# A change to a kernel

A Trainium2 kernel in raw Bass. Each change is traced through the code before it is run; then its result is given, and at the end why.

## The inputs

From the reference program:

~~~python
kernel_name = 'mk_macaron_d1_jaxref_r8_32adeb'
_drawn_inputs = setup_inputs
def setup_inputs(seed: int=0):
    np.random.seed(seed)
    _w = jnp.asarray
    def _L0_attn_setup():
        import jax, jax.numpy as jnp
        import numpy as np
        D_MODEL = 128
        NUM_HEADS = 16
        D_K = D_MODEL // NUM_HEADS
        MAX_SEQ_LEN = 512
        THETA = 10000.0
        def _rope_tables(seq_len):
            pos = jnp.arange(seq_len, dtype=jnp.float32)
            pair = jnp.arange(D_K // 2, dtype=jnp.float32)
            rates = THETA ** (-(2.0 * pair) / D_K)
            angles = pos[:, None] * rates[None, :]
            return (jnp.cos(angles), jnp.sin(angles))
        def _apply_rope(x, cos, sin):
            x_even = x[..., 0::2]
            x_odd = x[..., 1::2]
            r_even = x_even * cos - x_odd * sin
            r_odd = x_even * sin + x_odd * cos
            out = jnp.stack([r_even, r_odd], axis=-1)
            return out.reshape(x.shape)
        key = jax.random.key(seed)
        ks = jax.random.split(key, 5)
        x = jax.random.normal(ks[0], (1, 512, D_MODEL), dtype=jnp.float32)
        Wq = jax.random.truncated_normal(ks[1], -2.0, 2.0, (D_MODEL, D_MODEL), dtype=jnp.float32) * D_MODEL ** (-0.5)
        Wk = jax.random.truncated_normal(ks[2], -2.0, 2.0, (D_MODEL, D_MODEL), dtype=jnp.float32) * D_MODEL ** (-0.5)
        Wv = jax.random.truncated_normal(ks[3], -2.0, 2.0, (D_MODEL, D_MODEL), dtype=jnp.float32) * D_MODEL ** (-0.5)
        Wo = jax.random.truncated_normal(ks[4], -2.0, 2.0, (D_MODEL, D_MODEL), dtype=jnp.float32) * D_MODEL ** (-0.5)
        return {'x': x, 'Wq': Wq, 'Wk': Wk, 'Wv': Wv, 'Wo': Wo}
    _L0_attn_in = _L0_attn_setup()
    def _L0_ffn_setup():
        import jax, jax.numpy as jnp
        import numpy as np
        TOP_K = 2
        key = jax.random.key(seed)
        ks = jax.random.split(key, 6)
        B, L, D, E, F = (2, 256, 128, 8, 512)
        x = jax.random.normal(ks[0], (B, L, D), dtype=jnp.float32)
        Wg = jax.random.normal(ks[1], (D, E), dtype=jnp.float32) * D ** (-0.5)
        W1 = jax.random.normal(ks[2], (E, D, F), dtype=jnp.float32) * D ** (-0.5)
        b1 = jnp.zeros((E, F), dtype=jnp.float32)
        W2 = jax.random.normal(ks[3], (E, F, D), dtype=jnp.float32) * F ** (-0.5)
        b2 = jnp.zeros((E, D), dtype=jnp.float32)
        return {'x': x, 'Wg': Wg, 'W1': W1, 'b1': b1, 'W2': W2, 'b2': b2}
    _L0_ffn_in = _L0_ffn_setup()
    _d = {'L0_attn_x': _L0_attn_in['x'], 'L0_attn_Wq': _L0_attn_in['Wq'], 'L0_attn_Wk': _L0_attn_in['Wk'], 'L0_attn_Wv': _L0_attn_in['Wv'], 'L0_attn_Wo': _L0_attn_in['Wo'], 'L0_ffn_Wg': _L0_ffn_in['Wg'], 'L0_ffn_W1': _L0_ffn_in['W1'], 'L0_ffn_b1': _L0_ffn_in['b1'], 'L0_ffn_W2': _L0_ffn_in['W2'], 'L0_ffn_b2': _L0_ffn_in['b2']}
    _x0 = _d['L0_attn_x']
    _d['L0_attn_x'] = jax.random.normal(jax.random.fold_in(jax.random.key(seed), 1), (16, 256, 128), dtype=_x0.dtype)
    del _x0
    return _d
def setup_inputs(seed=0):
    import zlib
    import numpy as np
    out = dict(_drawn_inputs(seed))
    spreads = {'L0_ffn_b1': (0.0, 0.1), 'L0_ffn_b2': (0.0, 0.1)}
    factors = {}
    for name, (base, spread) in spreads.items():
        noise = np.random.default_rng([zlib.crc32(name.encode()), seed]).standard_normal(out[name].shape)
        drawn = base * np.exp(spread * noise) if base else spread * noise
        out[name] = jnp.asarray(drawn.astype(out[name].dtype))
    for name, factor in factors.items():
        out[name] = (out[name] * factor).astype(out[name].dtype)
    return out
~~~

## The kernel

This version passes the check below. Parts that the changes do not touch are left out, as marked.

~~~python
from contextlib import ExitStack
import numpy as np
import concourse.bass as bass
from concourse import mybir
F32, F16, BF16 = mybir.dt.float32, mybir.dt.float16, mybir.dt.bfloat16
I32, U32 = mybir.dt.int32, mybir.dt.uint32
ALU, ACT, AX = mybir.AluOpType, mybir.ActivationFunctionType, mybir.AxisListType
Offset = bass.IndirectOffsetOnAxis
P = 128
EPS = 1e-5
TOPK = 2
TILE = 256
SUB = TILE // P
SAT = 16.635532
BIG = 1e30
CH = 8
def later(j, n):
    return not isinstance(j, int) or j >= n
class Steps:
    def __init__(self, eng, sem):
        self.eng, self.sem, self.base, self.n = eng, sem, 0, 0
    def did(self, ins):
        self.n += 1
        ins.then_inc(self.sem, 1)
    def wait(self):
        self.eng.wait_ge(self.sem, self.base + self.n)
# ... lines 27 to 32 left out
def macaron(nc, x_in, Wq, Wk, Wv, Wo, Wg, W1, b1, W2, b2, rope_c, rope_s, out, parts=("f0", "at", "f1")):
    B, L, D = x_in.shape
    E, _, F = W1.shape
    N = B * L
    NT = N // P
    NC = NT // CH
    FT = F // P
    KT = TOPK * NT
    EB = (E - 1).bit_length()
    NJ = TOPK * N // TILE + E - 1
    NJ += -NJ % 3
    NR = NJ // 3
    NS = NJ * SUB
    H, DK = 16, D // 16
    HW = 32
    G = 4
# ... lines 49 to 54 left out
    with ctx:
        def sb(name, shape, dt):
            return ctx.enter_context(nc.sbuf_tensor(name, shape, dt))
        def sem(name):
            return ctx.enter_context(nc.semaphore(name))
        xn_table = nc.dram_tensor("xn_table", [N, 2 * D], F16, kind="Internal").ap()
        y_table = nc.dram_tensor("y_table", [TOPK * N + NS * P, D], F32, kind="Internal").ap()
        bank = [ctx.enter_context(nc.psum_tensor(f"bank{i}", [P, 512], F32)) for i in range(8)]
        x = sb("x", [P, NT, D], F32)
        stats = sb("stats", [P, 2 * CH, 6], F32)
        mean = sb("mean", [P, 2 * CH], F32)
        rstd = sb("rstd", [P, 2 * CH], F32)
        ln_w = sb("ln_w", [P, 4, 2 * CH], F32)
        warm = sb("warm", [1, 8], F32)
        xf = sb("xf", [P, CH, D], F32)
        ident = sb("ident", [P, P], F32)
        ident_h = sb("ident_h", [P, P], F16)
        ident_b = sb("ident_b", [P, P], BF16)
        below = sb("below", [P, P], F16)
        ones_h = sb("ones_h", [P, P], F16)
# ... lines 75 to 77 left out
        pow_i = sb("pow_i", [P, KT], I32)
        pow_c = sb("pow_c", [P, KT], F32)
        small = sb("small", [P, 8], F32)
        rank_c = sb("rank_c", [P, E], F32)
        slot_c = sb("slot_c", [P, NS], F32)
        tile_lo = sb("tile_lo", [1, NJ], F32)
        w1_hl = sb("w1_hl", [P, 2, E * F], F16)
        w2_hl = sb("w2_hl", [P, 2, E * F], F16)
        wg_f = sb("wg_f", [P, E], F32)
        wg_hl = sb("wg_hl", [P, 2, E], F16)
        b1_rows = sb("b1_rows", [E * FT, P], F32)
# ... lines 89 to 95 stand in the diff
        top = sb("top", [P, TOPK, NT], F32)
        cmx = sb("cmx", [P, NT], F32)
        oh = sb("oh", [P, TOPK, NT, E], F32)
        member = sb("member", [P, NT, E], F16)
        tot = sb("tot", [P, E, NT], F32)
        cum = sb("cum", [P, E, NT], F32)
        before = sb("before", [P, E], F32)
        cnt = sb("cnt", [P, E], F32)
        cnt_i = sb("cnt_i", [P, E], I32)
        cnt_j = sb("cnt_j", [P, E], I32)
        ends = sb("ends", [P, E], F32)
        off = sb("off", [P, E], F32)
        pos = sb("pos", [P, TOPK, NT], F32)
        pos_i = sb("pos_i", [P, KT], I32)
        half_i = sb("half_i", [P, 2, KT], I32)
        half = sb("half", [P, 2, KT], BF16)
# ... lines 112 to 118 stand in the diff
        zero_h = sb("zero_h", [P, P], BF16)
        pos_u = sb("pos_u", [P, NT, TOPK], U32)
        rows_i = sb("rows_i", [P, NS], U32)
        past = sb("past", [1, NJ, E], F32)
        exp_f = sb("exp_f", [1, NJ + 2], F32)
        code_f = sb("code_f", [1, NR], F32)
        code = sb("code", [1, NR], I32)
        xs = sb("xs", [P, 3, SUB, 2 * D], F16)
        xT = sb("xT", [P, 3, 2, TILE], F16)
        hid = sb("hid", [P, 3, FT, TILE], F32)
        hid_hl = sb("hid_hl", [P, 3, 2, FT, TILE], F16)
# ... lines 130 to 137 left out
        y_cur = sb("y_cur", [P, 2, 2 * TOPK], U32)
        yg = sb("yg", [P, 2, 2, TOPK, D], F32)
        stats2 = sb("stats2", [P, 2, 4, 6], F32)
        ln_s = sb("ln_s", [P, 4, 4], F32)
        mean_s = sb("mean_s", [P, 2, 4], F32)
        rstd_s = sb("rstd_s", [P, 2, 4], F32)
# ... lines 144 to 151 left out
        q_s = sb("q_s", [P, 2, 2, H, HW], F16)
        k_s = sb("k_s", [P, 2, H, HW], F16)
# ... lines 154 to 156 left out
        den = sb("den", [P, 2, 4, G], F32)
        att = sb("att", [P, 2, G, 4, DK], F32)
        attT = sb("attT", [P, L], F32)
        s_x = sem("s_x")
        s_wa = sem("s_wa"); s_wt = sem("s_wt"); s_wtc = sem("s_wtc"); s_aconst = sem("s_aconst"); s_vz = sem("s_vz")
        at = {n: sem(f"at_{n}") for n in (
            "var", "sd", "xa", "xaT", "xaTc", "qkv", "vtmp", "vext", "rot", "hi", "lo", "qkT", "qkTc", "S", "max",
            "qmT", "qmTc", "ST", "exp", "PV", "Oc", "OT", "att", "attT", "attTc", "wo", "xadd", "cur", "yg0", "yg1", "stats", "dev")}
# ... lines 165 to 171 stand in the diff
        s_pool = sem("s_pool"); s_steps = sem("s_steps")
        s_out = sem("s_out")
        def ffn_sems(k):
            one = ("norm", "high", "split", "tab", "tr", "trc", "lgt", "member", "count", "top", "gate", "slots", "lo",
                   "hi", "inv", "idx", "rows_in", "xT", "hmm", "gelu", "hs", "ymm", "y", "comb", "cur")
            f = {name: sem(f"f{k}_{name}") for name in one}
            f["got"] = [sem(f"f{k}_got{u}") for u in range(3)]
            f["put"] = [sem(f"f{k}_put{u}") for u in range(3)]
            f["yc"] = [sem(f"f{k}_yc{u}") for u in range(2 * NC)] if k else None
# ... lines 181 to 183 left out
        def wait(eng, name, value):
            if not isinstance(value, int) or value > 0:
                eng.wait_ge(at[name], value)
        def sequences(eng, turn, st=None, per=0):
            def at_b(b):
                turn(b, b % 2, lambda k: 0 <= b + k < B, lambda k: (b + k) // 2)
            for b in range(-4, 4):
                at_b(b)
            rounds = (B - 8) // 2
            with eng.Fori(0, rounds) as i:
# ... lines 194 to 214 left out
        def deviation(eng, st, st6, work, mean_out, rstd_out, n, settle=None):
            def c(k):
                return small[:, k:k + 1].broadcast_to([P, n])
            def tt(out_ap, a, b_ap, op, hold=True):
                ins = eng.tensor_tensor(out_ap, a, b_ap, op)
                if hold:
                    st.did(ins)
                    st.wait()
                return ins
            w = work
            even, odd = st6[:, :, 1], st6[:, :, 4]
            tt(w[0], even, odd, ALU.add, False)
            tt(w[1], even, odd, ALU.subtract, False)
            tt(w[2], st6[:, :, 2], st6[:, :, 5], ALU.add)
            tt(mean_out, w[0], c(HALF), ALU.mult, False)
            tt(w[3], w[1], w[1], ALU.mult)
            tt(w[1], w[3], c(QUARTER), ALU.mult)
            tt(w[3], w[1], w[2], ALU.add)
            tt(w[1], w[3], c(PER_D), ALU.mult)
            tt(w[2], w[1], c(EPS_K), ALU.add)
            if settle is None:
                tt(w[0], w[2].bitcast(I32), c(MINUS), ALU.mult, False)
                tt(w[3], w[2], c(MINUS), ALU.mult)
                tt(rstd_out.bitcast(I32), w[0], c(MAGIC), ALU.add)
            else:
                settle()
                st.did(eng.tensor_copy(w[0], w[2].bitcast(I32)))
                tt(w[3], w[2], c(MINUS), ALU.mult)
                tt(w[1], w[0], c(MINUS), ALU.mult)
                tt(w[0], w[1], c(MAGIC), ALU.add)
                settle()
                st.did(eng.tensor_copy(rstd_out.bitcast(I32), w[0]))
                st.wait()
            for k in range(3):
                tt(w[0], rstd_out, rstd_out, ALU.mult)
                tt(w[1], w[0], w[3], ALU.mult)
                tt(w[2], w[1], c(THREE), ALU.add)
                ins = tt(rstd_out, rstd_out, w[2], ALU.mult, k < 2)
            return ins
# ... lines 254 to 257 left out
        def _(sp):
            for c in range(NC):
                sp.dma_start(x[:, c * CH:(c + 1) * CH, :],
                             x_rows[c * CH * P:(c + 1) * CH * P, :].rearrange("(t p) d -> p t d", p=P)).then_inc(s_xc[c], 16)
            sp.dma_start(wg_f[:, :], Wg).then_inc(s_small, 16)
            sp.dma_start(b1_rows[:, :], b1.rearrange("e (t p) -> (e t) p", p=P)).then_inc(s_small, 16)
            sp.dma_start(b2_r[:, :], b2.rearrange("(o e) d -> o (e d)", o=1).broadcast_to([P, E * D])).then_inc(s_small, 16)
            for n, w in enumerate((Wq, Wk, Wv, Wo)):
                sp.dma_start(w_rows[:, n, :], w).then_inc(s_wa, 16)
# ... lines 267 to 281 stand in the diff
                f = ffns[k]
                with sp.Fori(0, NC) as c:
                    sp.wait_ge(f["split"], (c + 1) * (CH // 2 if k else 1))
                    sp.dma_start(xn_table.rearrange("(c t p) w -> c p t w", p=P, t=CH)[bass.ds(c, 1)].rearrange("c p t w -> p (c t) w"),
                                 xn_hl[:, bass.ds(c * CH, CH), :, :].rearrange("p t h d -> p t (h d)")).then_inc(f["tab"], 16)
                if k == 0:
                    def leave(j, u):
                        sp.wait_ge(f["y"], j + 1)
                        sp.dma_start(y_table.rearrange("(j s p) d -> j p s d", p=P, s=SUB)[bass.ds(j, 1)].rearrange("j p s d -> p (j s) d"),
                                     ys[:, u, :, :]).then_inc(f["put"][u], 16)
                    with sp.Fori(0, NR) as i:
# ... lines 293 to 295 left out
                for u in range(3):
                    sp.wait_ge(f["put"][u], 32 * NR)
                yt = y_table[0:TOPK * N, :].rearrange("(k c t p) d -> k c p t d", k=TOPK, t=CH // 2, p=P)
                for c in range(2 * NC):
                    for kk in range(TOPK):
                        sp.dma_start(yc(c)[:, kk, :, :], yt[kk, c]).then_inc(f["yc"][c], 16)
            def store(k):
                if k is None:
                    sp.wait_ge(at["xadd"], B)
                    sp.dma_start(out_rows.rearrange("(t p) d -> p t d", p=P), x[:, :, :]).then_inc(s_out, 16)
                    sp.wait_ge(s_out, 16)
                    return
                f = ffns[k]
                with sp.Fori(0, 2 * NC) as c:
                    sp.wait_ge(f["comb"], c + 1)
                    sp.dma_start(out_rows.rearrange("(c t p) d -> c p t d", p=P, t=CH // 2)[bass.ds(c, 1)].rearrange("c p t d -> p (c t) d"),
                                 x[:, bass.ds(c * (CH // 2), CH // 2), :]).then_inc(s_out, 16)
                sp.wait_ge(s_out, 16 * 2 * NC)
# ... lines 314 to 320 left out
        def _(pool):
# ... lines 322 to 330 left out
            for m in (ident, ident_h, ident_b):
# ... lines 332 to 338 left out
            pool.iota(pow_i[:, :], pattern=[[1, KT]], base=127 - 6, channel_multiplier=0)
            pool.iota(rank_c[:, :], pattern=[[-1, E]], base=E, channel_multiplier=0, **iota)
            pool.iota(slot_c[:, :], pattern=[[P, NS]], base=TOPK * N, channel_multiplier=1, **iota)
            pool.iota(tile_lo[:, :], pattern=[[TILE, NJ]], base=0, channel_multiplier=0, **iota).then_inc(s_const, 1)
# ... lines 343 to 346 left out
            st.did(pool.memset(v_ext[:, :, :, :, :], 0.0))
            st.wait()
            pool.affine_select(out=mask_qk[:, :, :], in_=mask_qk[:, :, :], compare_op=ALU.is_ge, fill=-1e9, base=0,
                               pattern=[[0, 4], [-1, P]], channel_multiplier=1)
            pool.affine_select(out=mask_kq[:, :, :], in_=mask_kq[:, :, :], compare_op=ALU.is_ge, fill=-1e9, base=0,
                               pattern=[[0, 4], [1, P]], channel_multiplier=-1)
            pool.memset(k_s[:, :, :, 3 * DK], 1.0)
            pool.memset(v_ext[:, :, :, :, DK], 1.0).then_inc(s_aconst, 1)
# ... lines 355 to 369 stand in the diff
            def attention():
# ... lines 371 to 393 stand in the diff
                        settle(b)
                        pool.tensor_copy(v_ext[:, par, :, :, 0:DK],
                                         v_tmp[:, :, :].rearrange("p t (h d) -> p t h d", d=DK)).then_inc(at["vext"], 1)
                for u in range(3):
                    pool.wait_ge(ffns[0]["put"][u], 16 * NR)
                sequences(pool, turn, st, DEV_STEPS_P)
            def ffn(k):
                f = ffns[k]
                with pool.Fori(0, KT // 8) as i:
                    runs = oh_hi[:, bass.ds(i * 8, 8), :]
                    pool.wait_ge(f["lo"], i + 1)
                    pool.tensor_tensor(runs, runs, pow_c[:, bass.ds(i * 8, 8)].unsqueeze(2).broadcast_to([P, 8, NS]),
                                       ALU.mult).then_inc(f["hi"], 1)
                pool.wait_ge(f["idx"], 1)
                pool.wait_ge(f["tab"], 16 * NC)
                def pick(j, u):
                    pool.tensor_copy(cur[:, u, :, :].rearrange("p a b -> p (a b)"),
                                     idx[:, bass.ds(j, 1), :, :].rearrange("p j a b -> p (j a b)")).then_inc(f["cur"], 1)
                def gather(j, u):
                    pool.wait_ge(f["tab"], 16 * NC)
                    settle(j)
                    for h in range(SUB):
                        pool.indirect_dma_start(out=xs[:, u, h, :], out_offset=None, in_=xn_table,
                                                in_offset=Offset(ap=cur[:, u, 0, h:h + 1], axis=0)).then_inc(f["got"][u], 16)
                def scatter(j, u):
                    pool.wait_ge(f["y"], j - 5)
                    settle(j)
                    for h in range(SUB):
                        pool.indirect_dma_start(out=y_table, out_offset=Offset(ap=cur[:, u, 1, h:h + 1], axis=0),
                                                in_=ys[:, u, h, :], in_offset=None).then_inc(f["put"][u], 16)
                pick(0, 0)
                for j in range(3):
                    if j < 2:
                        pick(j + 1, j + 1)
                    pool.wait_ge(f["cur"], j + 1)
                    gather(j, j)
                def step(i, u):
# ... lines 431 to 436 left out
                    pool.wait_ge(f["cur"], j + 1)
# ... lines 438 to 445 left out
                for j in range(NJ, NJ + 6 if k > 0 else NJ):
                    i, u = divmod(j, 3)
                    pool.wait_ge(f["got"][u], 32 * NR)
                    pool.wait_ge(f["put"][u], 32 * (i - 2))
                    pick(j, u)
                    pool.wait_ge(f["cur"], j + 1)
# ... lines 452 to 458 left out
        def _(pe):
            pe.wait_ge(s_const, 1)
            pe.wait_ge(s_small, 48)
            pe.transpose(bank[5][:, 0:E * FT], b1_rows[:, :], ident[0:E * FT, 0:E * FT]).then_inc(s_b1, 1)
            def h16(b):
                return bank[b][:, :].bitcast(F16)
            def attention():
                pe.wait_ge(s_wa, 16 * 6)
                pe.wait_ge(s_b1, 2)
# ... lines 468 to 472 left out
                def job_s(b, par, n):
# ... lines 474 to 476 left out
                    dst = bank[n % 2]
# ... lines 478 to 490 left out
                def job_st(b, par, n):
# ... lines 492 to 494 left out
                    dst = bank[2 + n % 2]
# ... lines 496 to 521 left out
                def turn(b, par, has, pair):
                    scores, maxima, front, back = has(0), has(1), has(2), has(-1)
                    if back:
                        pe.wait_ge(at["Oc"], 4 * b)
                        wait(pe, "qkTc", 2 * (b + 2) if not isinstance(b, int) or b + 1 < B else 2 * B)
# ... lines 527 to 530 left out
                    for n in range(12):
# ... lines 532 to 547 left out
                        if back and n == 2:
                            pe.wait_ge(at["att"], b)
                            wait(pe, "xaTc", b + 3 if front else B)
# ... lines 551 to 569 left out
                    if front:
                        for t in range(2):
                            pe.wait_ge(at["lo"], 2 * (b + 2) + t + 1)
                            for g in range(G):
                                c = slice(4 * g, 4 * g + 4)
                                pe.transpose(h16(6 + t)[:, g * P:(g + 1) * P],
                                             q_s[:, par, t, c, :].rearrange("p h w -> p (h w)"), ident_h[:, :])
                                ins = pe.transpose(h16(6 + t)[:, (G + g) * P:(G + g + 1) * P],
                                                   k_s[:, t, c, :].rearrange("p h w -> p (h w)"), ident_h[:, :])
                            ins.then_inc(at["qkT"], 1)
                    if maxima:
                        pe.wait_ge(at["max"], 12 * (b + 2))
                        wait(pe, "xadd", b)
                        wait(pe, "xaTc", b + 3 if front else B)
                        for t in range(2):
                            for g in range(G):
                                ins = pe.transpose(h16(5)[:, g * L + t * P:g * L + (t + 1) * P],
                                                   q_s[:, 1 - par, t, 4 * g:4 * g + 4, :].rearrange("p h w -> p (h w)"),
                                                   ident_h[:, :])
                        ins.then_inc(at["qmT"], 1)
# ... lines 590 to 631 stand in the diff
                        pe.wait_ge(f["xT"], j)
                    for s in range(SUB):
                        for h in range(2):
                            ins = pe.transpose(h16(6)[:, h * TILE + s * P:h * TILE + (s + 1) * P],
                                               xs[:, u, s, h * P:(h + 1) * P], ident_h[:, :])
                    ins.then_inc(f["rows_in"], 1)
                def first(j, u, ex):
                    pe.wait_ge(f["xT"], j + 1)
                    if later(j, 3):
                        pe.wait_ge(f["gelu"], j - 2)
                    for ft in range(FT):
                        dst = bank[2 * u + ft // 2][:, (ft % 2) * TILE:(ft % 2 + 1) * TILE]
                        w = [w1_hl[:, h, bass.ds(ex * F + ft * P, P)] for h in range(2)]
                        pe.matmul(dst, w[0], xT[:, u, 0, :], start=True, stop=False)
                        pe.matmul(dst, w[0], xT[:, u, 1, :], start=False, stop=False)
                        ins = pe.matmul(dst, w[1], xT[:, u, 0, :], start=False, stop=True)
                    ins.then_inc(f["hmm"], 1)
                def second(j, u, ex):
                    pe.wait_ge(f["hs"], j + 1)
                    if later(j, 1):
                        pe.wait_ge(f["y"], j)
                    for s in range(SUB):
                        dst = bank[7][:, s * D:(s + 1) * D]
                        for ft in range(FT):
                            hh = [hid_hl[:, u, h, ft, s * P:(s + 1) * P] for h in range(2)]
                            w = [w2_hl[:, h, bass.ds(ex * F + ft * D, D)] for h in range(2)]
                            pe.matmul(dst, hh[0], w[0], start=(ft == 0), stop=False)
# ... lines 659 to 683 left out
        def _(act):
            act.wait_ge(s_const, 1)
            act.wait_ge(s_small, 48)
            act.activation(wg_hl[:, 0, :], wg_f[:, :], ACT.Copy).then_inc(s_wg, 2)
            act.wait_ge(s_b1, 1)
            act.activation(b1_c[:, :], bank[5][:, 0:E * FT], ACT.Copy).then_inc(s_b1, 1)
            def attention():
                act.wait_ge(s_wt, 1)
                act.activation(w_qkv[:, :], bank[5][:, 0:3 * D], ACT.Copy)
                act.activation(w_o[:, :], bank[5][:, 3 * D:4 * D], ACT.Copy).then_inc(s_wtc, 1)
                act.activation(warm[0:1, 7:8], ident[0:1, 0:1], ACT.Exp)
                act.wait_ge(s_aconst, 1)
                def outputs(b, j):
# ... lines 697 to 699 left out
                    act.activation(o_sb[:, j, :], bank[4][:, 0:L], ACT.Copy).then_inc(at["Oc"], 1)
                def turn(b, par, has, pair):
                    scores, maxima, front, back = has(0), has(1), has(2), has(-1)
                    for n in range(12):
# ... lines 704 to 710 left out
                        if front and n == 1:
                            act.wait_ge(at["xaT"], b + 3)
                            wait(act, "qkv", 2 * (b + 2))
                            act.activation(xaT[:, :], bank[5][:, 0:L], ACT.Copy).then_inc(at["xaTc"], 1)
                        if back and n == 2:
                            act.wait_ge(at["attT"], b)
                            wait(act, "wo", b - 1)
                            act.activation(attT[:, :], bank[5][:, 0:L], ACT.Copy).then_inc(at["attTc"], 1)
                        if front and n == 4:
                            wait(act, "vext", b + 2)
                            for t in range(2):
                                act.wait_ge(at["qkv"], 2 * (b + 2) + t + 1)
                                act.activation(v_tmp[:, t, :], bank[6 + t][:, 2 * D:3 * D], ACT.Copy).then_inc(at["vtmp"], 1)
                        if front and n in (6, 8):
# ... lines 725 to 728 left out
                            act.activation(q_s[:, par, t, :, 0:2 * DK].rearrange("p h (c d) -> p h c d", c=2),
                                           rot[:, t, 0, :, :].unsqueeze(2).broadcast_to([P, H, 2, DK]), ACT.Copy)
                            act.activation(k_s[:, t, :, 0:4 * DK].rearrange("p h (c d) -> p h c d", c=4)[:, :, 0:3:2, :],
                                           rot[:, t, 1, :, :].unsqueeze(2).broadcast_to([P, H, 2, DK]),
                                           ACT.Copy).then_inc(at["hi"], 1)
                    if scores:
                        outputs(b, 3)
                    if front:
# ... lines 737 to 739 left out
                        for dst, first in ((qT, 0), (kT, G)):
                            ins = act.activation(dst[:, par, :, P:L], bank[7][:, :].bitcast(F16)[:, first * P:(first + G) * P]
                                                 .rearrange("p (g s) -> p g s", g=G), ACT.Copy)
                        ins.then_inc(at["qkTc"], 1)
                    if maxima:
                        act.wait_ge(at["qmT"], b + 2)
                        wait(act, "ST", 12 * (b + 1))
                        act.activation(qmT[:, :, :].rearrange("p g s -> p (g s)"), bank[5][:, :].bitcast(F16), ACT.Copy).then_inc(at["qmTc"], 1)
                sequences(act, turn)
            def ffn(k):
                f = ffns[k]
# ... lines 751 to 774 stand in the diff
                act.activation(warm[0:1, 3 * k + 1:3 * k + 2], ident[0:1, 0:1], ACT.Gelu_apprx_tanh)
                act.wait_ge(f["idx"], 1)
                def gelu(j, u, ex):
                    act.wait_ge(f["hmm"], j + 1)
                    if later(j, 3):
                        act.wait_ge(f["hs"], j - 2)
                    for ft in range(FT):
                        ins = act.activation(hid[:, u, ft, :], bank[2 * u + ft // 2][:, (ft % 2) * TILE:(ft % 2 + 1) * TILE],
                                             ACT.Gelu_apprx_tanh, bias=b1_c[:, bass.ds(ex * FT + ft, 1)])
# ... lines 784 to 789 left out
                with act.Fori(1, NR) as i:
# ... lines 791 to 797 left out
        def _(dve):
            st = Steps(dve, s_dve)
            dve.memset(idx[:, :, :, :], 0)
            dve.memset(exp_f[:, :], 0.0)
            st.did(dve.memset(before[:, :], 0.0))
            st.wait()
            dve.wait_ge(s_small, 48)
            dve.wait_ge(s_wg, 2)
            dve.tensor_tensor(wg_hl[:, 1, :], wg_f[:, :], wg_hl[:, 0, :], ALU.subtract).then_inc(s_wg, 1)
# ... lines 807 to 811 left out
            def normalise():
                for c in range(0, NC, 2):
                    for t in range(2 * CH):
                        if t % CH == 0:
                            dve.wait_ge(s_xc[c + t // CH], 16)
# ... lines 817 to 831 left out
            def attention():
                dve.wait_ge(s_aconst, 1)
                dve.wait_ge(s_wa, 16 * 6)
                def maximum(b, par, n):
# ... lines 836 to 838 left out
                    dst = q_s[:, par, t, :, 3 * DK].rearrange("p (g j) -> p g j", g=G)[:, g0:g0 + ng, j]
# ... lines 840 to 852 left out
                def statistics(b, par, has):
                    wait(dve, "dev", b + 2)
                    if has(-2):
                        dve.wait_ge(at["xadd"], b - 1)
# ... lines 857 to 862 left out
                    ins.then_inc(at["stats"], 1)
                def after(b, par):
# ... lines 865 to 871 left out
                    hi = xn_hl[:, bass.ds(2 * b, 2), 0, :]
                    st.did(dve.tensor_copy(hi, xo[:, :, :]))
                    st.wait()
                    dve.tensor_tensor(xn_hl[:, bass.ds(2 * b, 2), 1, :], xo[:, :, :], hi, ALU.subtract).then_inc(ffns[1]["split"], 1)
                def rope(b, t):
# ... lines 877 to 879 left out
                    wait(dve, "hi", 2 * b + t - 1)
# ... lines 881 to 891 left out
                    dve.tensor_tensor(rot[:, t, :, :, :].rearrange("p a h d -> p (a h) d"), r_a[:, :, :], r_b[:, :, :],
                                      ALU.add).then_inc(at["rot"], 1)
                    dve.wait_ge(at["rot"], 2 * b + t + 1)
                def low(b, par, t):
                    dve.wait_ge(at["hi"], 2 * b + t + 1)
                    dve.tensor_tensor(q_s[:, par, t, :, 2 * DK:3 * DK], rot[:, t, 0, :, :], q_s[:, par, t, :, 0:DK], ALU.subtract)
                    dve.tensor_tensor(k_s[:, t, :, DK:2 * DK], rot[:, t, 1, :, :], k_s[:, t, :, 0:DK],
                                      ALU.subtract).then_inc(at["lo"], 1)
                def turn(b, par, has, pair):
                    scores, maxima, front, back = has(0), has(1), has(2), has(-1)
                    if front:
                        wait(dve, "xaT", b + 2)
                        dve.wait_ge(at["dev"], b + 3)
# ... lines 905 to 920 left out
                    for n in range(12):
                        if maxima:
                            maximum(b + 1, 1 - par, n)
                        if back and n == 5:
                            dve.wait_ge(at["wo"], b)
                            xt = x[:, bass.ds(2 * (b - 1), 2), :]
                            dve.tensor_tensor(xt, bank[5][:, 0:L].rearrange("p (t d) -> p t d", t=2), xt, ALU.add).then_inc(at["xadd"], 1)
# ... lines 928 to 935 left out
                        if has(-3) and n == 9:
                            if not front:
                                dve.wait_ge(at["dev"], b + 3)
# ... lines 939 to 948 left out
                dve.wait_ge(at["xadd"], B)
            def ffn(k):
# ... lines 951 to 953 left out
                dve.wait_ge(f["lgt"], NC)
# ... lines 955 to 974 left out
                dve.tensor_tensor(member[:, :, :], oh[:, 0, :, :], oh[:, 1, :, :], ALU.add).then_inc(f["member"], 1)
# ... lines 976 to 994 left out
                st.did(dve.tensor_tensor_scan(ends[:, :], ones_f[:, 0:E], cnt[:, :], 0.0, ALU.mult, ALU.add))
                st.wait()
                st.did(dve.tensor_tensor(off[:, :], ends[:, :], cnt[:, :], ALU.subtract))
                st.wait()
                st.did(dve.tensor_tensor(off[:, :], off[:, :], before[:, :], ALU.subtract))
                st.wait()
                st.did(dve.tensor_tensor(tot[:, :, :], tot[:, :, :], off[:, :].unsqueeze(2).broadcast_to([P, E, NT]), ALU.add))
                st.wait()
                st.did(dve.tensor_tensor(cum[:, :, :].rearrange("p e t -> p (e t)"), bank[3][:, 0:E * NT],
                                         tot[:, :, :].rearrange("p e t -> p (e t)"), ALU.add))
                for kk, tmp in enumerate((eq, lg2)):
                    st.wait()
                    st.did(dve.tensor_tensor(tmp[:, :, :], oh[:, kk, :, :], cum[:, :, :].rearrange("p e t -> p t e"), ALU.mult))
                for kk, tmp in enumerate((eq, lg2)):
                    st.wait()
                    st.did(dve.tensor_reduce(pos[:, kk, :], tmp[:, :, :], AX.X, ALU.add))
                st.wait()
                st.did(dve.tensor_copy(pos_i[:, :], pos[:, :, :].rearrange("p k t -> p (k t)")))
                st.did(dve.tensor_copy(pos_u[:, :, :], pos[:, :, :].rearrange("p k t -> p t k")))
                st.wait()
                lop = P.bit_length() - 1
                st.did(dve.tensor_scalar(half_i[:, 0, :], pos_i[:, :], lop, 0, ALU.logical_shift_right, ALU.logical_shift_left))
# ... lines 1017 to 1044 stand in the diff
                st.did(dve.tensor_tensor(used[:, :], used[:, :], slot_c[:, :], ALU.mult))
                st.wait()
                st.did(dve.tensor_tensor(idx[:, 6:NJ + 6, 1, :], used[:, :].rearrange("p (j s) -> p j s", s=SUB),
                                         rows_i[:, :].rearrange("p (j s) -> p j s", s=SUB), ALU.add))
                dve.tensor_scalar(idx[:, 0:NJ, 0, :], rows_i[:, :].rearrange("p (j s) -> p j s", s=SUB), N - 1, None,
                                  ALU.bitwise_and).then_inc(f["idx"], 1)
                st.wait()
                def load_x(j, u):
                    dve.wait_ge(f["rows_in"], j + 1)
                    if later(j, 3):
                        dve.wait_ge(f["hmm"], j - 2)
                    dve.tensor_copy(xT[:, u, :, :].rearrange("p h s -> p (h s)"),
                                    bank[6][:, :].bitcast(F16)[:, 0:2 * TILE]).then_inc(f["xT"], 1)
                def split(j, u):
                    dve.wait_ge(f["gelu"], j + 1)
                    if later(j, 3):
# ... lines 1061 to 1063 left out
                    dve.tensor_tensor(hid_hl[:, u, 1, :, :], hid[:, u, :, :], hid_hl[:, u, 0, :, :], ALU.subtract).then_inc(f["hs"], 1)
                def leave(j, u, i, ex):
                    dve.wait_ge(f["ymm"], j + 1)
                    if later(i, 1):
                        dve.wait_ge(f["put"][u], (16 if k == 0 else 32) * i)
                    dve.tensor_tensor(ys[:, u, :, :], bank[7][:, 0:SUB * D].rearrange("p (s d) -> p s d", s=SUB),
                                      b2_r[:, bass.ds(ex * D, D)].unsqueeze(1).broadcast_to([P, SUB, D]),
                                      ALU.add).then_inc(f["y"], 1)
# ... lines 1072 to 1105 left out
                dve.wait_ge(f["comb"], 2 * NC)
# ... lines 1107 to 1118 left out
    return (np.repeat(cos, 2, axis=1).astype(f), np.stack([-sin, sin], axis=-1).reshape(length, dk).astype(f))
def kernel(**inputs):
# ... lines 1121 to 1124 left out
    B, L, D = given["L0_attn_x"].shape
# ... lines 1126 to 1134 left out
~~~

## The check

Each version is built for the chip and then run in the instruction-level simulator with its race detector on. The run must end, and the outputs must be finite and agree with the reference within bounds. A version can fail by a data race, a semaphore race, a deadlock, NaN or inf, wrong values, a read of memory that it has not written, or a refusal by the build. The simulator fills memory that was never written with NaN and refuses most reads of bytes that still belong to an earlier tile. The race detector takes semaphore waits and drains, with what follows from them, as order. Queue order serves between TensorE's matmuls and transposes, except in the row-tile case below; on another engine it does not order a compute instruction's write after an earlier compute instruction's read, whatever the distance. It also counts as data races, when nothing orders them, two engines on one PSUM bank and 32-partition quadrant, reads included; two matmuls from different row tiles of one tiling mode into one bank and quadrant; and two Pool instructions in which different Q7 cores both read or both write the same 16 partitions, the cores being counted from each operand's start partition. A wait on an engine's compute instruction covers its earlier compute instructions. Most reads of SBUF or PSUM bytes last written under another tensor's name are refused, padding included.

## Change 1, to the kernel above

~~~diff
--- before.py
+++ after.py
@@ -89,7 +89,7 @@
         b1_c = sb("b1_c", [P, E * FT], F32)
         b2_r = sb("b2_r", [P, E * D], F32)
         xn_hl = sb("xn_hl", [P, NT, 2, D], F16)
-        xnT = sb("xnT", [P, CH, 2, P], F16)
+        xnT = sb("xnT", [P, 2, CH, 2, P], F16)
         lg = sb("lg", [P, NT, E], F32)
         lg2 = sb("lg2", [P, NT, E], F32)
         eq = sb("eq", [P, NT, E], F32)
@@ -112,7 +112,7 @@
         gate = sb("gate", [P, TOPK, NT], F32)
         oh_lo = sb("oh_lo", [P, KT, P], BF16)
         oh_hi = sb("oh_hi", [P, KT, NS], BF16)
-        stage = sb("stage", [P, E * F // 2], F32)
+        stage = sb("stage", [P, 2, E * F // 2], F32)
         used = sb("used", [P, NS], F32)
         idx = sb("idx", [P, NJ + 6, 2, SUB], U32)
         cur = sb("cur", [P, 3, 2, SUB], U32)
@@ -165,7 +165,7 @@
         s_xc = [sem(f"s_xc{c}") for c in range(NC)]
         s_wp = sem("s_wp")
         s_const = sem("s_const")
-        s_w1 = sem("s_w1"); s_w2 = sem("s_w2"); s_small = sem("s_small")
+        s_w1 = [sem(f"s_w1_{n}") for n in range(2)]; s_small = sem("s_small")
         s_w1h = sem("s_w1h"); s_w1l = sem("s_w1l"); s_w2h = sem("s_w2h"); s_w2l = sem("s_w2l")
         s_wg = sem("s_wg"); s_b1 = sem("s_b1")
         s_dve = sem("s_dve")
@@ -267,15 +267,15 @@
             for t, r in ((cos, rope_c), (sin, rope_s)):
                 sp.dma_start(t[:, :, :], r.rearrange("(t p) d -> p t d", p=P)).then_inc(s_wa, 16)
             for n in range(4):
-                if n > 0:
-                    sp.wait_ge(s_w1h, n)
-                    sp.wait_ge(s_w1l, n)
+                if n > 1:
+                    sp.wait_ge(s_w1h, n - 1)
+                    sp.wait_ge(s_w1l, n - 1)
                 e = slice(n % 2 * E // 2, (n % 2 + 1) * E // 2)
                 if n < 2:
-                    sp.dma_start(stage[:, :].rearrange("p (e f) -> p e f", e=E // 2), W1[e].rearrange("e d f -> d e f")).then_inc(s_w1, 16)
+                    sp.dma_start(stage[:, n % 2, :].rearrange("p (e f) -> p e f", e=E // 2), W1[e].rearrange("e d f -> d e f")).then_inc(s_w1[n % 2], 16)
                 else:
-                    sp.dma_start(stage[:, :].rearrange("p (e t d) -> p e t d", e=E // 2, t=FT),
-                                 W2[e].rearrange("e (t p) d -> p e t d", p=P)).then_inc(s_w1, 16)
+                    sp.dma_start(stage[:, n % 2, :].rearrange("p (e t d) -> p e t d", e=E // 2, t=FT),
+                                 W2[e].rearrange("e (t p) d -> p e t d", p=P)).then_inc(s_w1[n % 2], 16)
             def attention():
                 pass
             def ffn(k):
@@ -355,15 +355,13 @@
             def low_half(n):
                 w, c = weight_halves()[n]
                 pool.wait_ge(s_w1h, n + 1)
-                pool.tensor_tensor(w[:, 1, c], stage[:, :], w[:, 0, c], ALU.subtract).then_inc(s_w1l, 1)
+                pool.tensor_tensor(w[:, 1, c], stage[:, n % 2, :], w[:, 0, c], ALU.subtract).then_inc(s_w1l, 1)
             for c in range(NC):
                 tiles = slice(c * CH, (c + 1) * CH)
                 pool.wait_ge(ffns[0]["high"], c + 1)
                 pool.tensor_tensor(xn_hl[:, tiles, 1, :], xf0(c), xn_hl[:, tiles, 0, :], ALU.subtract).then_inc(ffns[0]["split"], 1)
-                if c % 2 == 1:
-                    low_half(c // 2)
-            low_half(2)
-            low_half(3)
+            for n in range(4):
+                low_half(n)
             def settle(j):
                 if not isinstance(j, int):
                     pool.sem_inc(s_steps, 1)
@@ -371,23 +369,27 @@
                 y_rows = y_table[0:NS * P, :]
                 yg_sem = (at["yg0"], at["yg1"])
                 def turn(b, par, has, pair):
-                    if has(4):
-                        if not isinstance(b, int) or b >= -2:
-                            pool.wait_ge(yg_sem[par], 64 * pair(4))
-                        pool.tensor_copy(y_cur[:, par, :], pos_u[:, bass.ds(2 * (b + 4), 2), :].rearrange("p t k -> p (t k)")).then_inc(at["cur"], 1)
-                        wait(pool, "stats", b + 3)
-                        pool.wait_ge(at["cur"], b + 5)
-                        settle(b)
-                        for t in range(2):
-                            for kk in range(TOPK):
-                                n = t * TOPK + kk
-                                pool.indirect_dma_start(out=yg[:, par, t, kk, :], out_offset=None, in_=y_rows,
-                                                        in_offset=Offset(ap=y_cur[:, par, n:n + 1], axis=0)).then_inc(yg_sem[par], 16)
-                    if has(3) or has(-2):
-                        pool.wait_ge(at["stats"], b + 4)
-                        wait(pool, "dev", b + 3)
-                        deviation(pool, st, stats2[:, 1 - par, :, :], [ln_s[:, k, :] for k in range(4)],
-                                  mean_s[:, 1 - par, :], rstd_s[:, 1 - par, :], 4, lambda: settle(b)).then_inc(at["dev"], 1)
+                    def rows():
+                        if has(4):
+                            if not isinstance(b, int) or b >= -2:
+                                pool.wait_ge(yg_sem[par], 64 * pair(4))
+                            pool.tensor_copy(y_cur[:, par, :], pos_u[:, bass.ds(2 * (b + 4), 2), :].rearrange("p t k -> p (t k)")).then_inc(at["cur"], 1)
+                            wait(pool, "stats", b + 3)
+                            pool.wait_ge(at["cur"], b + 5)
+                            settle(b)
+                            for t in range(2):
+                                for kk in range(TOPK):
+                                    n = t * TOPK + kk
+                                    pool.indirect_dma_start(out=yg[:, par, t, kk, :], out_offset=None, in_=y_rows,
+                                                            in_offset=Offset(ap=y_cur[:, par, n:n + 1], axis=0)).then_inc(yg_sem[par], 16)
+                    def deviations():
+                        if has(3) or has(-2):
+                            pool.wait_ge(at["stats"], b + 4)
+                            wait(pool, "dev", b + 3)
+                            deviation(pool, st, stats2[:, 1 - par, :, :], [ln_s[:, k, :] for k in range(4)],
+                                      mean_s[:, 1 - par, :], rstd_s[:, 1 - par, :], 4, lambda: settle(b)).then_inc(at["dev"], 1)
+                    for stage_of in (deviations, rows) if not later(b, 0) else (rows, deviations):
+                        stage_of()
                     if has(2):
                         wait(pool, "PV", 4 * (b + 1))
                         pool.wait_ge(at["vtmp"], 2 * (b + 3))
@@ -590,42 +592,48 @@
                 sequences(pe, turn)
             def ffn(k):
                 f = ffns[k]
-                with pe.Fori(0, NC) as c:
+                def transposes(c):
                     pe.wait_ge(f["split"], (c + 1) * (CH // 2 if k else 1))
+                    if c >= 2:
+                        pe.wait_ge(f["trc"], 2 * (c - 1))
                     for t in range(CH):
                         for h in range(2):
-                            ins = pe.transpose(h16(t // 4)[:, (t % 4 * 2 + h) * P:(t % 4 * 2 + h + 1) * P],
-                                               xn_hl[:, bass.ds(c * CH + t, 1), h, :].rearrange("p a d -> p (a d)"), ident_h[:, :])
+                            ins = pe.transpose(h16(c % 2 * 4 + t // 4)[:, (t % 4 * 2 + h) * P:(t % 4 * 2 + h + 1) * P],
+                                               xn_hl[:, c * CH + t, h, :], ident_h[:, :])
                         if t % 4 == 3:
                             ins.then_inc(f["tr"], 1)
-                    if k == 0:
-                        pe.wait_ge(s_wg, 3)
+                def logits(c):
                     for t in range(CH):
                         if t % 4 == 0:
                             pe.wait_ge(f["trc"], c * 2 + t // 4 + 1)
-                        dst = bank[2][:, bass.ds((c * CH + t) * E, E)]
-                        pe.matmul(dst, xnT[:, t, 0, :], wg_hl[:, 0, :], start=True, stop=False)
-                        pe.matmul(dst, xnT[:, t, 1, :], wg_hl[:, 0, :], start=False, stop=False)
-                        ins = pe.matmul(dst, xnT[:, t, 0, :], wg_hl[:, 1, :], start=False, stop=True)
+                        dst = bank[2][:, (c * CH + t) * E:(c * CH + t + 1) * E]
+                        pe.matmul(dst, xnT[:, c % 2, t, 0, :], wg_hl[:, 0, :], start=True, stop=False)
+                        pe.matmul(dst, xnT[:, c % 2, t, 1, :], wg_hl[:, 0, :], start=False, stop=False)
+                        ins = pe.matmul(dst, xnT[:, c % 2, t, 0, :], wg_hl[:, 1, :], start=False, stop=True)
                     ins.then_inc(f["lgt"], 1)
+                if k == 0:
+                    pe.wait_ge(s_wg, 3)
+                    pe.wait_ge(s_b1, 2)
+                transposes(0)
+                for c in range(1, NC):
+                    transposes(c)
+                    logits(c - 1)
+                logits(NC - 1)
                 pe.wait_ge(f["member"], 1)
                 m = member[:, :, :].rearrange("p t e -> p e t")
                 pe.matmul(bank[3][:, 0:E * NT], below[:, :], m, start=True, stop=True)
                 pe.matmul(bank[3][:, E * NT:2 * E * NT], ones_h[:, :], m, start=True, stop=True).then_inc(f["count"], 1)
-                inv = bank[4][:, 0:NS]
+                inv = bank[6][:, 0:NS]
                 pe.wait_ge(f["hi"], 1)
                 pe.matmul(inv, zero_h[:, :], oh_hi[:, 0, :], start=True, stop=False)
-                with pe.Fori(0, KT // 8) as i:
-                    pe.wait_ge(f["hi"], i + 1)
-                    for mm in range(8):
-                        kt = i * 8 + mm
-                        pe.matmul(inv, oh_lo[:, bass.ds(kt, 1), :].rearrange("p a s -> p (a s)"),
-                                  oh_hi[:, bass.ds(kt, 1), :].rearrange("p a s -> p (a s)"), start=False, stop=False)
+                for kt in range(KT):
+                    if kt % 8 == 0:
+                        pe.wait_ge(f["hi"], kt // 8 + 1)
+                    pe.matmul(inv, oh_lo[:, kt, :], oh_hi[:, kt, :], start=False, stop=False)
                 pe.matmul(inv, zero_h[:, :], oh_hi[:, 0, :], start=False, stop=True).then_inc(f["inv"], 1)
                 pe.wait_ge(f["idx"], 1)
                 if k == 0:
                     pe.wait_ge(s_w1l, 4)
-                    pe.wait_ge(s_b1, 2)
                 def turn(j, u, i):
                     pe.wait_ge(f["got"][u], 32 * (i + 1))
                     if later(j, 1):
@@ -751,24 +759,28 @@
                 def transposed(c):
                     for q in range(2):
                         act.wait_ge(f["tr"], 2 * c + q + 1)
-                        act.activation(xnT[:, 4 * q:4 * q + 4, :, :].rearrange("p a b c -> p (a b c)"),
-                                       bank[q][:, :].bitcast(F16), ACT.Copy).then_inc(f["trc"], 1)
+                        if c >= 2:
+                            act.wait_ge(f["lgt"], c - 1)
+                        act.activation(xnT[:, c % 2, 4 * q:4 * q + 4, :, :].rearrange("p a b c -> p (a b c)"),
+                                       bank[c % 2 * 4 + q][:, :].bitcast(F16), ACT.Copy).then_inc(f["trc"], 1)
                 def high_half(n):
                     w, c = weight_halves()[n]
-                    act.wait_ge(s_w1, 16 * (n + 1))
-                    act.activation(w[:, 0, c], stage[:, :], ACT.Copy).then_inc(s_w1h, 1)
+                    act.wait_ge(s_w1[n % 2], 16 * (n // 2 + 1))
+                    act.activation(w[:, 0, c], stage[:, n % 2, :], ACT.Copy).then_inc(s_w1h, 1)
                 if k == 0:
                     for c in range(NC):
                         act.wait_ge(f["norm"], c + 1)
                         act.activation(xn_hl[:, c * CH:(c + 1) * CH, 0, :], xf0(c), ACT.Copy).then_inc(f["high"], 1)
-                        if c % 2 == 1:
-                            transposed(c - 1)
-                            transposed(c)
-                            high_half(c // 2)
-                    high_half(2)
-                    high_half(3)
+                        if c == 1:
+                            transposed(0)
+                            transposed(1)
+                    high_half(0)
+                    transposed(2)
+                    transposed(3)
+                    for n in range(1, 4):
+                        high_half(n)
                 else:
-                    with act.Fori(0, NC) as c:
+                    for c in range(NC):
                         transposed(c)
                 act.wait_ge(f["top"], 1)
                 act.activation(gate[:, :, :], top[:, :, :], ACT.Sigmoid).then_inc(f["gate"], 1)
@@ -1017,28 +1029,28 @@
                 st.did(dve.tensor_scalar(half_i[:, 1, :], pos_i[:, :], 32 - lop, 32 - lop, ALU.logical_shift_left, ALU.logical_shift_right))
                 st.wait()
                 dve.tensor_copy(half[:, :, :], half_i[:, :, :]).then_inc(f["slots"], 1)
-                st.did(dve.tensor_tensor(past[:, :, :], ends[0:1, :].unsqueeze(1).broadcast_to([1, NJ, E]),
-                                         tile_lo[:, :].unsqueeze(2).broadcast_to([1, NJ, E]), ALU.is_le))
-                st.wait()
-                st.did(dve.tensor_reduce(exp_f[:, 2:NJ + 2], past[:, :, :], AX.X, ALU.add))
-                st.wait()
-                st.did(dve.tensor_scalar(exp_f[:, 2:NJ + 2], exp_f[:, 2:NJ + 2], float(E - 1), None, ALU.min))
-                st.wait()
-                st.did(dve.tensor_copy(code_f[:, :], exp_f[:, 4:NJ + 2:3]))
-                for n in (3, 2, 1, 0):
-                    st.wait()
-                    st.did(dve.scalar_tensor_tensor(out=(code if n == 0 else code_f)[:, :], in0=code_f[:, :], scalar=float(1 << EB),
-                                                    in1=exp_f[:, n:n + 3 * NR - 2:3], op0=ALU.mult, op1=ALU.add))
                 dve.wait_ge(f["slots"], 1)
                 with dve.Fori(0, KT // 8) as i:
                     for dst, width, n in ((oh_hi, NS, 0), (oh_lo, P, 1)):
                         ins = dve.tensor_tensor(dst[:, bass.ds(i * 8, 8), :], iota_lo[:, 0:width].unsqueeze(1).broadcast_to([P, 8, width]),
                                                 half[:, n, bass.ds(i * 8, 8)].unsqueeze(2).broadcast_to([P, 8, width]), ALU.is_equal)
                     ins.then_inc(f["lo"], 1)
+                st.did(dve.tensor_tensor(past[:, :, :], ends[0:1, :].unsqueeze(1).broadcast_to([1, NJ, E]),
+                                         tile_lo[:, :].unsqueeze(2).broadcast_to([1, NJ, E]), ALU.is_le))
+                st.wait()
+                st.did(dve.tensor_reduce(exp_f[:, 2:NJ + 2], past[:, :, :], AX.X, ALU.add))
+                st.wait()
+                st.did(dve.tensor_scalar(exp_f[:, 2:NJ + 2], exp_f[:, 2:NJ + 2], float(E - 1), None, ALU.min))
+                st.wait()
+                st.did(dve.tensor_copy(code_f[:, :], exp_f[:, 4:NJ + 2:3]))
+                for n in (3, 2, 1, 0):
+                    st.wait()
+                    st.did(dve.scalar_tensor_tensor(out=(code if n == 0 else code_f)[:, :], in0=code_f[:, :], scalar=float(1 << EB),
+                                                    in1=exp_f[:, n:n + 3 * NR - 2:3], op0=ALU.mult, op1=ALU.add))
                 dve.wait_ge(f["gate"], 1)
                 st.did(dve.tensor_scalar(gate[:, :, :], gate[:, :, :], 0.5, None, ALU.mult))
                 dve.wait_ge(f["inv"], 1)
-                found = bank[4][:, 0:NS]
+                found = bank[6][:, 0:NS]
                 st.did(dve.tensor_scalar(used[:, :], found, 0.0, None, ALU.is_equal))
                 st.did(dve.tensor_scalar(rows_i[:, :], found.bitcast(U32), 16, TOPK * N - 1, ALU.logical_shift_right, ALU.bitwise_and))
                 st.wait()
~~~

### Trace

1. The diff, hunk by hunk.
- `xnT` becomes `[P, 2, CH, 2, P]` F16, so two slots and 4096 more bytes per partition.
- `stage` becomes two slots, 8192 more bytes per partition.
- `s_w1` becomes a list of two semaphores, and `s_w2` goes.
- SP loads weight part n into `stage[:, n % 2]`, waiting from n = 2 on `s_w1h`/`s_w1l` >= n - 1.
- Pool's `low_half` runs after all four splits.
- Pool's attention turn becomes `rows()` and `deviations()`, with deviations first when b < 0.
- PE router: transposes into banks `c % 2 * 4 + t // 4` (0, 1, 4, 5), a pipeline of transposes and logits, `inv` in bank 6, and the `s_b1` wait moved up.
- ACT: the `xnT` slot, banks as on PE, a wait on `lgt`, and a new order of `high_half`.
- DVE: the `past`/`code` chain moves behind the one-hots; `found` is in bank 6.

2. Sizes: E=8, N=4096, NT=32, NC=4, KT=64, NJ=39, NR=13, NS=78. SBUF grows by 12 KiB. Several allocations are not printed, so no total can be formed.

3. Stage slots. Can DMA n=2 overwrite slot 0 early? It waits for `s_w1h` >= 1 and `s_w1l` >= 1, so ACT's copy and Pool's subtraction of part 0 are complete. DMA n=3 waits for 2 and 2. ACT waits on `s_w1[n % 2]` at 16, 16, 32, 32. On slot 0 the second DMA is issued only after the first was consumed, so no two DMAs in flight share a semaphore, the case the Trainium skill's DMA page warns about. Pool's `pool.wait_ge(s_w1h, n + 1)` orders its reads.

4. Could the startup lock? SP sits at n=2 until Pool reaches `low_half(0)`. Pool first does four splits, needing `high` 1 to 4. ACT does high 0 and 1, then `transposed(0)` and `transposed(1)`, which need `tr` 2 and 4; PE needs split 1 and 2 for those, and Pool gives both. ACT then does high 2 and 3, `high_half(0)`, `transposed(2)`. PE's order is T0, T1, L0, T2, L1, T3, L2, L3. T2 needs trc >= 2, already met, and ACT's `lgt` >= 1 comes from L0, which needs trc 2. T3 needs trc 4, met after `transposed(1)`. The chain moves forward. The table writes on SP come after its weight loads, and Pool's low halves do not need the table.

5. Slots of `xnT` and banks inside one router pass. T2 rewrites banks 0 and 1 after trc >= 2, that is after both copies of c=0. T3 rewrites 4 and 5 after trc >= 4. ACT rewrites `xnT` slot 0 at c=2 after `lgt` >= 1, and slot 1 at c=3 after 2. Bank 2 takes columns up to 32 * 8 = 256, and bank 3 takes 512. Each logit group is closed before the next opens, so clearing bits in bank 2 loses nothing.

6. Bank 5 at k=0. The bias transpose wrote it and ACT read it into `b1_c`. PE now has `pe.wait_ge(s_b1, 2)` before T0, and ACT increments to 2 by that read. T1's write of bank 5 is ordered here.

7. Bank 6 for `inv`. The next writer is the row transpose after `pe.wait_ge(f["idx"], 1)`, and DVE's reads of `found` precede the `idx` increment, with `st.wait()` between. At k=1, bank 6's ACT copies fall under the `qkTc` wait of 2 * B in the back part of PE's turn. The 64 `oh` matmuls wait on `hi` each eighth, 1 to 8.

8. The DVE move. `past` reads `ends` and `tile_lo`, settled earlier. `code` is written before the `idx` increment on the same engine, and a wait on a compute instruction covers its engine's earlier compute instructions. Its own chain keeps every `st.wait()`. The one-hot loop contains no `did`, so the step count is unaffected.

9. Pool's turn order. At b=-4 only rows(0) runs. At b=-3 deviations waits for `stats` >= 1, which needs gather 0 from the previous turn; then rows(1). At b=-2 deviations needs `stats` >= 2, fed by gather 1. From b=0 the old order returns. No gather waits on a deviation that itself needs that gather.

10. Banks 4 and 5 at k=1, after attention, are new for the router's transposes. Who used them last? Bank 4 was read by ACT's `outputs`, and PE's back part waits `pe.wait_ge(at["Oc"], 4 * b)`, 64 at b=16, which covers all of them. Banks 0 and 1 are covered by `max` 12 * 16 at b=14.

Bank 5 is different. Its last reader is DVE in turn 16, n == 5: `dve.wait_ge(at["wo"], b)` and then `dve.tensor_tensor(xt, bank[5][:, 0:L]...).then_inc(at["xadd"], 1)`, the sixteenth `xadd`. PE's printed wait on that semaphore is `wait(pe, "xadd", b)` under `maxima`, last at b=14, so value 14. In turn 16 only `back` holds for PE (15 < 16); later turns have none of its four flags. `sequences(pe, turn)` ends directly at `def ffn(k)`.

11. Does the router's own wait close it? At k=1, T1 waits for `split` >= 2 * 4 = 8. `split` is raised by `after`, under `has(-3)` at n == 9, once per block. Block 7 is done in DVE turn 10, six turns before the sixteenth `xadd`. By the start of turn 16, blocks 0 to 12 are done, so `split` is already 13. T0 waits for 4 and touches banks 0 and 1. T1 has no `trc` wait, because `c >= 2` is false. `s_wg` and `s_b1` are waited on only at k=0. So after the last output projection PE may run T0 and go on to T1, whose t = 4 to 7 transposes write bank 5, with no order after DVE's read of that bank.

12. Could something unseen order it? Part of PE's turn is left out, but such a wait would have to follow block 15's projection in turn 16 or later; the verdict rests on the printed lines. `wo` orders the DVE read after PE's write, not the reverse. The old router used banks 0 to 3 before `member`, and bank 4 later, so it never met this reader. The PSUM page of the Trainium skill says TensorE writing a bank and quadrant while VectorE reads it is a collision that the hardware does not arbitrate. Full-height accesses share all four quadrants.

13. Ranking: the startup, staging and Pool reorder close on their waits. The unordered pair on bank 5, between PE's T1 of the second feed-forward part and DVE's last residual addition, holds whatever the timing for a detector that takes only waits and drains, with what follows from them, as order. The forecast is a data race there. The remaining doubt is a left-out wait on PE.

Verdict before the run: it fails with a data race (chance of passing: 14 in 100).

### Result

The version failed with a data race.

~~~text
PsumBankConflict: PSUM bank conflict (core 0): PE WRITE(bank5) and the earlier DVE READ(bank5) both use PSUM bank 5, partitions 0-31, and nothing orders them: the earlier instruction is DVE instruction #1046 and engine PE is only synchronized with DVE instructions through #1043.
Prior Instruction I-10093 : DVE TensorTensor wait:S[at_wo]>=16 out=[dt.float32@x_set+3840:[[4096, 128], [1, 256]]] in=[dt.float32@bank5_set:[[512, 128], [1, 256]], dt.float32@x_set+3840:[[4096, 128], [1, 256]]] op=AluOpType.add  update:S[at_xadd]++1
Current Instruction I-5568 :  PE Matmult out=[dt.float16@bank5_set:[[1024, 128], [1, 128]]] in=[dt.float16@ident_h_set:[[128, 128], [1, 128]], dt.float16@xn_hl_set+3072:[[8192, 128], [1, 128]]] start_tensor_calc=True stop_tensor_calc=True is_transpose=True tile_size=(128, 128) tile_position=(0, 0) 
~~~

## Trying a fix

Step 10 found it: the message's DVE read, waiting for `at_wo` >= 16 and raising `at_xadd`, is the last residual addition. The PE write reads `xn_hl` at offset 3072, tile 12, so it is T1, t = 4, h = 0. PE is ordered behind DVE only through #1043, short of #1046. T1 needs `xadd` >= B.

~~~diff
--- before.py
+++ after.py
@@ -597,4 +597,6 @@
                     if c >= 2:
                         pe.wait_ge(f["trc"], 2 * (c - 1))
+                    if k and c == 1:
+                        pe.wait_ge(at["xadd"], B)
                     for t in range(CH):
                         for h in range(2):
~~~

The sixteenth `xadd` is raised by the reading instruction itself, so waiting for B orders T1 after it. No deadlock should follow: that addition needs `wo` 16, issued before the second router. T0 stays free on banks 0 and 1; T3 follows T1 on bank 5. Bank 4 is covered by `Oc` 64, and bank 6 is written only after `member`. The doubt is a second fault in left-out attention lines or in space. Chance of passing: 88 in 100.

The patched version passed the check.

The run confirms that waiting for `xadd` >= B before T1 closes the reported pair and that no second fault shows in the simulator; the patched version was not run on a chip. It cures the fault and keeps the whole change. It gives up a possible overlap of T1's first four tiles, which write bank 4, with the last addition; the wait could also stand just before t = 4.

## Why change 1 failed

Two engines on one PSUM bank and quadrant need an order between them: the check states this rule. Before the change, PE next wrote bank 5 only after `pe.wait_ge(f["idx"], 1)`, which follows DVE's `dve.wait_ge(at["xadd"], B)`.

The Trainium skill's PSUM page says that such an overlap raises an error and can return wrong data. A run on the chip could go wrong if the two overlap; no run shown here measures how often.

The trace in hindsight. The forecast was right, and by the real cause. Step 10 decided it, with step 11 showing that `split` cannot close the gap. One clause of step 12 is false: before `member` the old router used only banks 0 to 2, and it wrote bank 3 after `pe.wait_ge(f["member"], 1)`. The step's conclusion stands, since the old router did not touch bank 5. Steps 9, 11 and 12 leaned on left-out lines: where DVE's `stats` consumes the gathers, where DVE's turn calls `after`, and whether PE holds an unseen wait. For steps 11 and 12 the message settles what matters, since it finds no order between the two accesses, and the patched version, which keeps the same Pool order, settles step 9 for the simulator.

To carry over. When a later phase is moved onto PSUM banks that an earlier phase used, find the last access to each bank by every other engine, read or write, and check that the new phase's first access to the bank is ordered after it. A wait for that access's own increment or for that of a later compute instruction of the same engine gives this order, directly or through a chain of waits. A wait for the data being transposed, met turns earlier for another block, does not cover it.
